# Re-timing the hand-over from attention to the MoE: first expert's gate/up matmuls split into two-tile pieces, PSUM banks reassigned, layernorm order changed

A Trainium2 kernel in raw Bass, reviewed for correctness before it was run.

## The reference

~~~python
import numpy as np
import jax
import jax.numpy as jnp
def _softmax(x, axis=-1):
    return jax.nn.softmax(x, axis=axis)
def _gelu(x):
    return jax.nn.gelu(x, approximate=True)
def _silu(x):
    return jax.nn.silu(x)
def _sigmoid(x):
    return jax.nn.sigmoid(x)
def _layernorm(x, axis=-1, eps=1e-05):
    m = jnp.mean(x, axis=axis, keepdims=True)
    v = jnp.var(x, axis=axis, keepdims=True)
    return (x - m) / jnp.sqrt(v + eps)
def _scatter_add(tgt, idx, src, axis=0):
    return tgt.at[idx].add(src)
def _segment_sum(src, seg, n):
    return jax.ops.segment_sum(src, seg, n)
kernel_name = 'mk_sandwich_d1_jaxref_r8_7ac624'
def setup_inputs(seed: int=0):
    np.random.seed(seed)
    _w = jnp.asarray
    def _L0_attn_setup():
        import jax, jax.numpy as jnp
        import numpy as np
        B, S, HID = (1, 256, 512)
        H, HK, D = (32, 8, 128)
        L = D // 4
        key = jax.random.key(seed)
        ks = jax.random.split(key, 7)
        s = 0.02
        return {'hidden_states': jax.random.normal(ks[0], (B, S, HID), jnp.float32), 'Wq': jax.random.normal(ks[1], (H * D, HID), jnp.float32) * s, 'Wk_down': jax.random.normal(ks[2], (HK * L, HID), jnp.float32) * s, 'Wv_down': jax.random.normal(ks[3], (HK * L, HID), jnp.float32) * s, 'Wk_up': jax.random.normal(ks[4], (HK * D, HK * L), jnp.float32) * s, 'Wv_up': jax.random.normal(ks[5], (HK * D, HK * L), jnp.float32) * s, 'Wo': jax.random.normal(ks[6], (HID, H * D), jnp.float32) * s}
    _L0_attn_in = _L0_attn_setup()
    def _L0_ffn_setup():
        import jax, jax.numpy as jnp
        import numpy as np
        HIDDEN = 512
        MOE_INTER = 128
        SHARED_INTER = 512
        NUM_EXPERTS = 16
        TOP_K = 2
        def _moe_forward(x, gate_w, w_gate_up, w_down, shared_w_gate_up, shared_w_down):
            orig_shape = x.shape
            x2 = x.reshape(-1, orig_shape[-1])
            gu_s = x2 @ shared_w_gate_up.T
            g_s, u_s = jnp.split(gu_s, 2, axis=-1)
            shared_out = jax.nn.silu(g_s) * u_s @ shared_w_down.T
            logits = x2 @ gate_w.T
            probs = jax.nn.softmax(logits, axis=-1)
            topk_vals, topk_idx = jax.lax.top_k(probs, TOP_K)
            topk_vals = topk_vals / jnp.sum(topk_vals, axis=-1, keepdims=True)
            combine = jnp.sum(jax.nn.one_hot(topk_idx, NUM_EXPERTS, dtype=x2.dtype) * topk_vals[..., None], axis=1)
            gu = jnp.einsum('th,eih->eti', x2, w_gate_up)
            g, u = jnp.split(gu, 2, axis=-1)
            act = jax.nn.silu(g) * u
            out_e = jnp.einsum('eti,ehi->eth', act, w_down)
            moe_out = jnp.einsum('eth,te->th', out_e, combine)
            return (moe_out + shared_out).reshape(orig_shape)
        key = jax.random.key(seed)
        ks = jax.random.split(key, 6)
        s = 0.02
        hidden_states = jax.random.normal(ks[0], (2, 256, HIDDEN), dtype=jnp.float32)
        gate_w = jax.random.normal(ks[1], (NUM_EXPERTS, HIDDEN), dtype=jnp.float32) * s
        w_gate_up = jax.random.normal(ks[2], (NUM_EXPERTS, 2 * MOE_INTER, HIDDEN), dtype=jnp.float32) * s
        w_down = jax.random.normal(ks[3], (NUM_EXPERTS, HIDDEN, MOE_INTER), dtype=jnp.float32) * s
        shared_w_gate_up = jax.random.normal(ks[4], (2 * SHARED_INTER, HIDDEN), dtype=jnp.float32) * s
        shared_w_down = jax.random.normal(ks[5], (HIDDEN, SHARED_INTER), dtype=jnp.float32) * s
        return {'hidden_states': hidden_states, 'gate_w': gate_w, 'w_gate_up': w_gate_up, 'w_down': w_down, 'shared_w_gate_up': shared_w_gate_up, 'shared_w_down': shared_w_down}
    _L0_ffn_in = _L0_ffn_setup()
    _d = {'L0_attn_hidden_states': _L0_attn_in['hidden_states'], 'L0_attn_Wq': _L0_attn_in['Wq'], 'L0_attn_Wk_down': _L0_attn_in['Wk_down'], 'L0_attn_Wv_down': _L0_attn_in['Wv_down'], 'L0_attn_Wk_up': _L0_attn_in['Wk_up'], 'L0_attn_Wv_up': _L0_attn_in['Wv_up'], 'L0_attn_Wo': _L0_attn_in['Wo'], 'L0_ffn_gate_w': _L0_ffn_in['gate_w'], 'L0_ffn_w_gate_up': _L0_ffn_in['w_gate_up'], 'L0_ffn_w_down': _L0_ffn_in['w_down'], 'L0_ffn_shared_w_gate_up': _L0_ffn_in['shared_w_gate_up'], 'L0_ffn_shared_w_down': _L0_ffn_in['shared_w_down']}
    _x0 = _d['L0_attn_hidden_states']
    _d['L0_attn_hidden_states'] = jax.random.normal(jax.random.fold_in(jax.random.key(seed), 1), (4, 256, 512), dtype=_x0.dtype)
    del _x0
    return _d
def reference(L0_attn_hidden_states, L0_attn_Wq, L0_attn_Wk_down, L0_attn_Wv_down, L0_attn_Wk_up, L0_attn_Wv_up, L0_attn_Wo, L0_ffn_gate_w, L0_ffn_w_gate_up, L0_ffn_w_down, L0_ffn_shared_w_gate_up, L0_ffn_shared_w_down):
    def _L0_attn_ref(hidden_states, Wq, Wk_down, Wv_down, Wk_up, Wv_up, Wo):
        import jax, jax.numpy as jnp
        import numpy as np
        B, S, HID = (1, 256, 512)
        H, HK, D = (32, 8, 128)
        L = D // 4
        b, s, _ = hidden_states.shape
        q = (hidden_states @ Wq.T).reshape(b, s, H, D).transpose(0, 2, 1, 3)
        kc = (hidden_states @ Wk_down.T).reshape(b, s, HK, L).transpose(0, 2, 1, 3)
        vc = (hidden_states @ Wv_down.T).reshape(b, s, HK, L).transpose(0, 2, 1, 3)
        lat = jnp.concatenate([kc, vc], axis=-1).reshape(b, s, HK * 2 * L)
        k_cmp, v_cmp = jnp.split(lat, 2, axis=-1)
        k = (k_cmp @ Wk_up.T).reshape(b, s, HK, D).transpose(0, 2, 1, 3)
        v = (v_cmp @ Wv_up.T).reshape(b, s, HK, D).transpose(0, 2, 1, 3)
        n_rep = H // HK
        k = jnp.repeat(k, n_rep, axis=1)
        v = jnp.repeat(v, n_rep, axis=1)
        scale = 1.0 / jnp.sqrt(jnp.asarray(D, hidden_states.dtype))
        scores = jnp.einsum('bhqd,bhkd->bhqk', q, k) * scale
        causal = jnp.tril(jnp.ones((s, s), dtype=bool))
        scores = jnp.where(causal, scores, jnp.asarray(-1000000000.0, scores.dtype))
        attn = jax.nn.softmax(scores, axis=-1)
        out = jnp.einsum('bhqk,bhkd->bhqd', attn, v)
        out = out.transpose(0, 2, 1, 3).reshape(b, s, H * D)
        return out @ Wo.T
    def _L0_ffn_ref(hidden_states, gate_w, w_gate_up, w_down, shared_w_gate_up, shared_w_down):
        import jax, jax.numpy as jnp
        import numpy as np
        HIDDEN = 512
        MOE_INTER = 128
        SHARED_INTER = 512
        NUM_EXPERTS = 16
        TOP_K = 2
        def _moe_forward(x, gate_w, w_gate_up, w_down, shared_w_gate_up, shared_w_down):
            orig_shape = x.shape
            x2 = x.reshape(-1, orig_shape[-1])
            gu_s = x2 @ shared_w_gate_up.T
            g_s, u_s = jnp.split(gu_s, 2, axis=-1)
            shared_out = jax.nn.silu(g_s) * u_s @ shared_w_down.T
            logits = x2 @ gate_w.T
            probs = jax.nn.softmax(logits, axis=-1)
            topk_vals, topk_idx = jax.lax.top_k(probs, TOP_K)
            topk_vals = topk_vals / jnp.sum(topk_vals, axis=-1, keepdims=True)
            combine = jnp.sum(jax.nn.one_hot(topk_idx, NUM_EXPERTS, dtype=x2.dtype) * topk_vals[..., None], axis=1)
            gu = jnp.einsum('th,eih->eti', x2, w_gate_up)
            g, u = jnp.split(gu, 2, axis=-1)
            act = jax.nn.silu(g) * u
            out_e = jnp.einsum('eti,ehi->eth', act, w_down)
            moe_out = jnp.einsum('eth,te->th', out_e, combine)
            return (moe_out + shared_out).reshape(orig_shape)
        return _moe_forward(hidden_states, gate_w, w_gate_up, w_down, shared_w_gate_up, shared_w_down)
    x = L0_attn_hidden_states
    x = x + _layernorm(_L0_attn_ref(_layernorm(x, axis=-1), L0_attn_Wq, L0_attn_Wk_down, L0_attn_Wv_down, L0_attn_Wk_up, L0_attn_Wv_up, L0_attn_Wo), axis=-1)
    x = x + _layernorm(_L0_ffn_ref(_layernorm(x, axis=-1), L0_ffn_gate_w, L0_ffn_w_gate_up, L0_ffn_w_down, L0_ffn_shared_w_gate_up, L0_ffn_shared_w_down), axis=-1)
    return x
_drawn_inputs = setup_inputs
def setup_inputs(seed=0):
    import zlib
    import numpy as np
    out = dict(_drawn_inputs(seed))
    spreads = {}
    factors = {}
    for name, (base, spread) in spreads.items():
        noise = np.random.default_rng([zlib.crc32(name.encode()), seed]).standard_normal(out[name].shape)
        drawn = base * np.exp(spread * noise) if base else spread * noise
        out[name] = jnp.asarray(drawn.astype(out[name].dtype))
    for name, factor in factors.items():
        out[name] = (out[name] * factor).astype(out[name].dtype)
    return out
~~~

## The kernel before

This version passed the check below.

Parts that the change does not touch are left out, as marked.

~~~python
from contextlib import ExitStack
import concourse.bass as bass
from concourse import mybir
ALU = mybir.AluOpType
ACT = mybir.ActivationFunctionType
AX_X = mybir.AxisListType.X
F32 = mybir.dt.float32
F32R = mybir.dt.float32r
P = 128
EPS = 1e-5
MASKED = -1e30
B, S, HID = 4, 256, 512
NG, HPG, D = 8, 4, 128
T = B * S
TILES = T // P
CH = HID // P
PAIR = 2 * S
STEPS = 8
NSTEP = NG * STEPS
QT = (slice(0, P), slice(P, 3 * P))
SMAX = 4
NE, INTER, SHARED = 16, 128, 512
NX = NE + SHARED // INTER
HALF = 512
UNITS = 2 * NX
def build_program(nc, x, w_lat, w_q, w_o, w_kv, w_gate, w_gu, w_dn, out):
# ... lines 27 to 29 left out
    with top:
        def sem(name):
            return top.enter_context(nc.semaphore(name))
        def allocate(stack):
            return lambda name, shape, dt=F32: stack.enter_context(nc.sbuf_tensor(name, shape, dt))
        psS = top.enter_context(nc.psum_tensor("psS", [P, 2, 512], F32))
        psT = top.enter_context(nc.psum_tensor("psT", [P, 2, 512], F32))
        psO = top.enter_context(nc.psum_tensor("psO", [P, 512], F32))
        psQ = top.enter_context(nc.psum_tensor("psQ", [P, 512], F32))
        psW = top.enter_context(nc.psum_tensor("psW", [P, 512], F32))
        psKV = top.enter_context(nc.psum_tensor("psKV", [P, 512], F32))
        bank_gate = [psS[:, 0, :], psS[:, 1, :]]
        bank_up = [psT[:, 0, :], psT[:, 1, :]]
        bank_down = [psO[:], psQ[:], psW[:], psKV[:]]
        bank_turn = [psS[:, t % 2, :] for t in range(TILES)]
        bank_turn += [psQ[:], psKV[:], psQ[:], psKV[:], psS[:, 1, :], psT[:, 1, :], psQ[:], psW[:]]
        bank_lat = [psT[:, 0, :], psT[:, 1, :], psO[:]]
        sb = allocate(top)
        ident = sb("ident", [P, P])
        mask = sb("mask", [P, 3 * P])
        zero = sb("zero", [P, 1])
        waiter = sb("waiter", [P, 4])
        xT_hi = sb("xT_hi", [P, CH, T], F32R)
        xT_lo = sb("xT_lo", [P, CH, T], F32R)
        acc = sb("acc", [P, TILES, HID])
# ... lines 55 to 207 left out
        comb_e_done = sem("comb_e_done")
        y_added_dve = sem("y_added_dve")
        y_added_pool = sem("y_added_pool")
        def fp(t):
            return t.bitcast(F32)
        def wait(eng, s, value):
            if not (isinstance(value, int) and value <= 0):
                eng.wait_ge(s, value)
        order = [("x", p) for p in range(4)]
        order += [(kind, p) for p in range(4) for kind in ("a", "b")]
        order += [("y", p) for p in range(4)]
        nth = {what: i for i, what in enumerate(order)}
        def groups(eng, body):
            body(0, True, False)
            with eng.Fori(1, NG - 1) as g:
                body(g, False, False)
            body(NG - 1, False, True)
        block = top.enter_context(nc.Block())
        @block.sync
        def _(sp):
            for i in range(4):
                sp.dma_start(x_in[:, 2 * i:2 * i + 2, :], x_tiles[:, 2 * i:2 * i + 2, :]).then_inc(x_in_landed[i], 16)
                if i == 1:
                    sp.dma_start(wl_raw[:], w_lat.rearrange("p (c n) -> p c n", c=CH)).then_inc(wl_landed, 16)
            def pieces(g, first, last):
                if first:
                    sp.dma_start(wkv[:], w_kv[0].rearrange("p (a c d) -> p a c d", a=2, c=2)).then_inc(wkv_landed, 16)
                kinds = ((w_q, wq_cut), (w_o, wo_cut))
                turns = [(h, kind) for h in range(HPG) for kind in range(2)]
                for h, kind in sorted(turns, key=lambda turn: turn[1]) if first else turns:
                    weights, cut = kinds[kind]
                    slot = 2 * (h % 2) + kind
                    if not (first and h < 2):
                        wait(sp, cut, 4 * g + h - 1)
                    sp.dma_start(raw[:, slot, :], weights[HPG * g + h]).then_inc(raw_landed[slot], 16)
                if not first:
                    wait(sp, kv_mm, 4 * g)
                    sp.dma_start(wkv[:], w_kv[g].rearrange("p (a c d) -> p a c d", a=2, c=2)).then_inc(wkv_landed, 16)
            groups(sp, pieces)
            for i in range(4):
                sp.wait_ge(q_mm, NSTEP if i else NSTEP - 2)
                sp.dma_start(x1[:, 2 * i:2 * i + 2, :], x_tiles[:, 2 * i:2 * i + 2, :]).then_inc(x1_landed[i], 16)
            sp.wait_ge(kv_mm, 4 * NG)
            sp.dma_start(w_g[:], w_gate.rearrange("p (c e) -> p c e", c=CH)).then_inc(gate_landed, 16)
            sp.wait_ge(o_mm, NSTEP - 4)
            def expert(e, j, first):
                if not first:
                    wait(sp, gu_cut, e - 1)
                sp.dma_start(gu_raw[j][:], w_gu[e].rearrange("p (c n) -> p c n", c=CH)).then_inc(gu_landed[j], 16)
                if not first:
                    wait(sp, dn_cut, e - 1)
                sp.dma_start(dn_raw[j][:], w_dn[e]).then_inc(dn_landed[j], 16)
            expert(0, 0, True)
            sp.wait_ge(pT_mm, NSTEP - 1)
            expert(1, 1, True)
            with sp.Fori(1, NX // 2) as pair:
# ... lines 264 to 273 left out
        def _(pool):
# ... lines 275 to 302 left out
            def cut_outputs(g, h, first):
# ... lines 304 to 312 left out
                nc.gpsimd.tensor_tensor(wo_lo[:, slot, h], src, fp(wo_hi[:, slot, h]),
                                        ALU.subtract).then_inc(wo_cut, 1)
            def cut(g, first, last):
                if not first:
                    for h in range(HPG):
# ... lines 318 to 327 left out
                for h in range(1, HPG):
                    cut_queries(0, h, True)
                nc.gpsimd.memset(acc[:], 0.0).then_inc(acc_zeroed, 1)
                for h in range(HPG):
                    cut_outputs(0, h, True)
            groups(pool, cut)
            def residual(p):
                pool.wait_ge(x1_landed[p], 16)
                for k in range(2):
                    t = 2 * p + k
                    pool.wait_ge(normed, 2 * nth["a", p] + k + 1)
                    nc.gpsimd.tensor_tensor(x1[:, t, :], x1[:, t, :], acc[:, t, :], ALU.add).then_inc(x1_added_pool, 1)
            def cut_gate_up(i, j, first):
                e = 2 * i + j
                wait(pool, gu_landed[j], 16 * i + 16)
                if not first:
                    wait(pool, u_mm, 2 * e - 2)
                round_to(gu_hi[j][:], gu_raw[j][:]).then_inc(gu_hi_done, 1)
                wait(pool, gu_hi_done, e + 1)
                nc.gpsimd.tensor_tensor(gu_lo[j][:], gu_raw[j][:], fp(gu_hi[j][:]), ALU.subtract).then_inc(gu_cut, 1)
            def cut_down(i, j, first):
                e = 2 * i + j
                wait(pool, dn_landed[j], 16 * i + 16)
                if not first:
                    wait(pool, d_mm, 8 * e - 8)
                round_to(dn_hi[j][:], dn_raw[j][:]).then_inc(dn_hi_done, 1)
                wait(pool, dn_hi_done, e + 1)
# ... lines 355 to 357 left out
            scale_and_shift(("b", 0))
            pool.wait_ge(o_mm, NSTEP - 4)
            cut_gate_up(0, 0, True)
            scale_and_shift(("a", 1))
            residual(1)
            pool.wait_ge(gate_landed, 16)
            round_to(w_g_cut[:, :, 0, :], w_g[:]).then_inc(gate_hi_done, 1)
            pool.wait_ge(gate_hi_done, 1)
            nc.gpsimd.tensor_tensor(w_g_cut[:, :, 1, :], w_g[:], fp(w_g_cut[:, :, 0, :]),
                                    ALU.subtract).then_inc(gate_cut, 1)
            scale_and_shift(("b", 1))
            scale_and_shift(("a", 2))
            cut_down(0, 0, True)
            for what in (("b", 2), ("a", 3), ("b", 3)):
                scale_and_shift(what)
            pool.wait_ge(score_mm, 2 * NSTEP)
            cut_gate_up(0, 1, True)
            cut_down(0, 1, True)
            with pool.Fori(1, NX // 2) as pair:
                for j in range(2):
                    cut_gate_up(pair, j, False)
                    cut_down(pair, j, False)
            for p in range(4):
# ... lines 381 to 385 left out
        def _(pe):
            def three(dst, hi_l, lo_l, hi_r, lo_r, start, stop):
                nc.tensor.matmul(dst, hi_l, hi_r, start=start, stop=False)
                nc.tensor.matmul(dst, hi_l, lo_r, start=False, stop=False)
                return nc.tensor.matmul(dst, lo_l, hi_r, start=False, stop=stop)
            def turn(i, src):
                for c in range(CH):
                    mm = nc.tensor.transpose(bank_turn[i][:, c * P:(c + 1) * P], src[:, c * P:(c + 1) * P], ident[:])
                mm.then_inc(turn_mm, 1)
            pe.wait_ge(consts_ready, 1)
            for t in range(4):
                pe.wait_ge(normed, t + 1)
                wait(pe, xT_lo_done, t - 1)
                turn(t, x_in[:, t, :])
            def latents(j):
                half, hp = j // 4, j % 4
                pe.wait_ge(xT_lo_done, 4 * half + 4)
                wait(pe, lat_even_done, 2 * (j - 2))
                wait(pe, lat_odd_done, 2 * (j - 2))
                rows = slice(hp * P, (hp + 1) * P)
                cols = slice(half * PAIR, (half + 1) * PAIR)
                for c in range(CH):
                    if j == 0:
                        pe.wait_ge(wl_lo_done, c + 1)
                    mm = three(bank_lat[j % 3], wl_hi[:, c, rows], wl_lo[:, c, rows],
                               xT_hi[:, c, cols], xT_lo[:, c, cols], c == 0, c == CH - 1)
                mm.then_inc(lat_mm, 1)
            for j in range(4):
                latents(j)
                t = 4 + j
                pe.wait_ge(normed, t + 1)
                wait(pe, xT_lo_done, t - 1)
                turn(t, x_in[:, t, :])
            def keys(u, par):
                for c in range(2):
                    mm = nc.tensor.matmul(psKV[:], wkv[:, 0, c, :], lat[:, c, par * PAIR:(par + 1) * PAIR],
                                          start=c == 0, stop=c == 1)
                mm.then_inc(kv_mm, 1)
            def values(u, par):
                for t in range(4):
# ... lines 426 to 436 left out
            def scores(n, l):
# ... lines 438 to 441 left out
                for j in range(2):
# ... lines 443 to 447 left out
                    mm = three(psS[:, j, P:3 * P], q_hi[par][:, h, b_in, :], q_lo[par][:, h, b_in, :],
                               k_hi[par][:, ks], k_lo[par][:, ks], True, True)
                    mm.then_inc(score_mm, 1)
            def turn_probs(n, l):
                wait(pe, prob_done, 4 * n + 4)
                wait(pe, pT_lo_done, n)
                p_sb = s_sb[l % 2]
                for j in range(2):
# ... lines 456 to 458 left out
                    mm = nc.tensor.transpose(psT[:, 1, j * P:(j + 1) * P], p_sb[:, j, 2 * P:3 * P], ident[:])
                mm.then_inc(pT_mm, 1)
            def attend(n, l):
                par, b_in = l // 4, l % 4 // 2
                wait(pe, pT_lo_done, n + 1)
                if l % 4 == 0:
                    wait(pe, kv_lo_done, n // 2 + 2 if isinstance(n, int) else n // 2 + 2)
                wait(pe, o_lo_done, n)
                v0, v1 = 2 * b_in, 2 * b_in + 1
                three(psO[:], v_hi[par][:, v0, :], v_lo[par][:, v0, :], pT_hi[:, 0:512], pT_lo[:, 0:512], True, False)
                late = psO[:].rearrange("p (j q) -> p j q", j=2)[:, :, P:2 * P]
                mm = three(late, v_hi[par][:, v1, :], v_lo[par][:, v1, :],
                           pT_hi[:, 512:768].rearrange("p (j q) -> p j q", j=2),
                           pT_lo[:, 512:768].rearrange("p (j q) -> p j q", j=2), False, True)
                mm.then_inc(o_mm, 1)
            def project(m, lm, slot, bank=None):
                b_in, tt = lm % 4 // 2, lm % 2
                wait(pe, o_lo_done, m - tt + 2)
                if bank is None:
                    bank = psW[:]
                    wait(pe, w_added, m)
                for h in range(HPG):
                    at = slice(tt * P, (tt + 1) * P)
                    mm = three(bank, o_hi[:, b_in, h, at], o_lo[:, b_in, h, at],
                               wo_hi[:, slot, h, :], wo_lo[:, slot, h, :], h == 0, h == HPG - 1)
                mm.then_inc(w_mm, 1)
            pe.wait_ge(wkv_landed, 16)
            pe.wait_ge(lat_even_done, 8)
# ... lines 487 to 494 left out
                    values(0, 0)
                if h == 1:
                    scores(0, 0)
                if h > 1:
                    latents(2 + h)
            latents(6)
            latents(7)
            pe.wait_ge(lat_even_done, 16)
            pe.wait_ge(lat_odd_done, 16)
            def turn_x1(t):
                pe.wait_ge(normed, 2 * nth["b", t // 2] + t % 2 + 1)
                bank_read, count = ((q_lo_done, NSTEP), (kv_lo_done, 4 * NG), (xT_lo_done, TILES + 1),
                                    (xT_lo_done, TILES + 2), (score_max, SMAX * NSTEP), (pT_lo_done, NSTEP),
                                    (xT_lo_done, TILES + 3), (w_added, NSTEP))[t]
                pe.wait_ge(bank_read, count)
                turn(TILES + t, xn[:, t % 4, :])
            def steps(g, first, last):
                for l in range(STEPS):
                    n = STEPS * g + l
                    par, s = l // 4, l % 4
                    if not (last and l == STEPS - 1):
                        scores(n + 1, (l + 1) % STEPS)
                    turn_probs(n, l)
# ... lines 518 to 525 left out
                            (keys if s == 0 else values)(None, 1 - par)
                    if not (first and l < 2):
                        lm = (l - 2) % STEPS
                        if l == 2:
                            wait(pe, wo_cut, 4 * g + 4)
                        project(n - 2, lm, (g if l >= 2 else g + 1) % 2)
                    if last and l == 6:
                        turn_x1(0)
                        turn_x1(1)
                    attend(n, l)
            groups(pe, steps)
            project(NSTEP - 2, 6, (NG - 1) % 2)
            pe.wait_ge(pT_lo_done, NSTEP)
            project(NSTEP - 1, 7, (NG - 1) % 2, psT[:, 0, :])
            def logits_by_expert(th):
                if th == 0:
                    pe.wait_ge(gate_cut, 1)
                    pe.wait_ge(o_lo_done, NSTEP)
                else:
                    pe.wait_ge(by_expert_done, th)
                cols = slice(th * HALF, (th + 1) * HALF)
                for c in range(CH):
                    weights = w_g_cut[:, c, :, :].rearrange("p a e -> p (a e)")
                    nc.tensor.matmul(psO[0:2 * NE, :], weights, xT_hi[:, c, cols], start=c == 0, stop=False)
                    mm = nc.tensor.matmul(psO[0:2 * NE, :], weights, xT_lo[:, c, cols], start=False, stop=c == CH - 1)
                mm.then_inc(by_expert_mm, 1)
            def logits_by_token(th):
                pe.wait_ge(by_expert_done, th + 1)
                if th == 0:
                    pe.wait_ge(xT_lo_done, TILES + 4)
                for t in range(4 * th, 4 * th + 4):
                    for part in range(2):
                        mm = nc.tensor.matmul(psKV[:, t * NE:(t + 1) * NE], by_expert[:, t * P:(t + 1) * P],
                                              ident[0:2 * NE, part * NE:(part + 1) * NE],
                                              start=part == 0, stop=part == 1)
                mm.then_inc(router_mm, 1)
            def gate(w, e, th, j, first):
                if th == 0:
                    wait(pe, gu_cut, e + 1)
                if not first:
                    wait(pe, silu_done, w - 1)
                cols = slice(th * HALF, (th + 1) * HALF)
                for c in range(CH):
                    mm = three(bank_gate[th], gu_hi[j][:, c, 0:P], gu_lo[j][:, c, 0:P],
                               xT_hi[:, c, cols], xT_lo[:, c, cols], c == 0, c == CH - 1)
                mm.then_inc(g_mm, 1)
            def up(w, th, j, first):
                if not first:
                    wait(pe, hid_done, w - 1)
                cols = slice(th * HALF, (th + 1) * HALF)
                for c in range(CH):
                    mm = three(bank_up[th], gu_hi[j][:, c, P:2 * P], gu_lo[j][:, c, P:2 * P],
                               xT_hi[:, c, cols], xT_lo[:, c, cols], c == 0, c == CH - 1)
                mm.then_inc(u_mm, 1)
            def down(w, e, th, j, first):
                wait(pe, hid_lo_done, w + 1)
                if th == 0:
                    wait(pe, dn_cut, e + 1)
                for i in range(4):
                    if not first:
                        wait(pe, d_added, 4 * w + i - 3)
                    elif w == 0 and i == 0:
                        pe.wait_ge(by_expert_done, 2)
                    elif w == 0 and i == 3:
                        pe.wait_ge(router_step, 2)
                    at = slice(i * P, (i + 1) * P)
                    three(bank_down[i], hid_hi[th][:, at], hid_lo[th][:, at], dn_hi[j][:], dn_lo[j][:],
                          True, True).then_inc(d_mm, 1)
            turn_x1(2)
            turn_x1(3)
            pe.wait_ge(xT_lo_done, TILES + 4)
            logits_by_expert(0)
            pe.wait_ge(score_max, SMAX * NSTEP)
            gate(0, 0, 0, 0, True)
            turn_x1(4)
            turn_x1(5)
            logits_by_token(0)
            pe.wait_ge(w_added, NSTEP)
            up(0, 0, 0, True)
            turn_x1(6)
            turn_x1(7)
            pe.wait_ge(xT_lo_done, 2 * TILES)
            logits_by_expert(1)
            gate(1, 0, 1, 0, True)
            logits_by_token(1)
            up(1, 1, 0, True)
            def pair_units(i, first):
                for j in range(2):
                    for th in range(2):
                        w = 4 * i + 2 * j + th
                        if not (first and w < 2):
                            gate(w, 2 * i + j, th, j, False)
                            up(w, th, j, False)
                        if not (first and j == 0 and th == 0):
                            pj, pth = (j, 0) if th == 1 else (1 - j, 1)
                            down(w - 1, 2 * i + j - (1 - th), pth, pj, first and j == 0)
            pair_units(0, True)
            with pe.Fori(1, NX // 2) as i:
                pair_units(i, False)
            down(UNITS - 1, NX - 1, 1, 1, False)
        @block.vector
        def _(dve):
            def stats(what, src):
                i, t = nth[what], 2 * what[1]
                for k in range(2):
# ... lines 631 to 637 left out
                nc.vector.tensor_scalar(neg_mean[:, t:t + 2], mean_var[:, t:t + 2, 0], -1.0, None,
                                        ALU.mult).then_inc(veps_done, 1)
            def turned(i):
                t = i % TILES
                dve.wait_ge(xT_hi_done, i + 1)
                nc.vector.tensor_tensor(xT_lo[:, :, t * P:(t + 1) * P],
                                        bank_turn[i].rearrange("p (c q) -> p c q", c=CH),
                                        fp(xT_hi[:, :, t * P:(t + 1) * P]), ALU.subtract).then_inc(xT_lo_done, 1)
            def latent_low(c):
                dve.wait_ge(wl_hi_done, c + 1)
# ... lines 648 to 662 left out
            x_stats(3)
            def latents(j, e, copy):
                half, hp = j // 4, j % 4
                src = bank_lat[j % 3][64 * e:64 * e + 64, :].rearrange("p (b t c r) -> p r c b t", b=2, t=32, c=4)
# ... lines 667 to 701 left out
            def normalise_probs(n, l):
# ... lines 703 to 705 left out
                for i in range(4):
                    p = s_sb[l % 2][:, i // 2, QT[i % 2]]
                    nc.vector.tensor_scalar(p, p, rinv[:, l % 2, i:i + 1], None, ALU.mult).then_inc(prob_done, 1)
            dve.wait_ge(consts_ready, 3)
            k_low(1, 0)
# ... lines 711 to 721 left out
            dve.wait_ge(acc_zeroed, 1)
            def attn_stats(p):
                dve.wait_ge(w_added, NSTEP - 8 + 2 * p + 2)
                stats(("a", p), acc)
            def residual(p):
                dve.wait_ge(x1_landed[p], 16)
                for k in range(2):
                    t = 2 * p + k
                    dve.wait_ge(normed, 2 * nth["a", p] + k + 1)
                    nc.vector.tensor_tensor(x1[:, t, :], x1[:, t, :], acc[:, t, :], ALU.add).then_inc(x1_added_dve, 1)
            def x1_stats(p):
                if p < 2:
                    dve.wait_ge(x1_added_pool, 2 * p + 2)
                else:
                    dve.wait_ge(x1_added_dve, 2 * p - 2)
                stats(("b", p), x1)
            def add_tile(m, lm, bank=None):
                wait(dve, w_mm, m + 1)
                nc.vector.tensor_tensor(acc[:, lm, :], acc[:, lm, :], psW[:] if bank is None else bank,
                                        ALU.add).then_inc(w_added, 1)
            def steps(g, first, last):
                for l in range(STEPS):
# ... lines 744 to 748 left out
                    nc.vector.tensor_tensor(pT_lo[:], psT[:].rearrange("p a b -> p (a b)")[:, 0:768], fp(pT_hi[:]),
                                            ALU.subtract).then_inc(pT_lo_done, 1)
                    if not (last and par == 1):
                        q_low(n + 5, 1 - par, s)
                        if s == 0:
                            k_low(4 * g + 2 * par + 3, 1 - par)
                        if s == 1:
                            v_low(4 * g + 2 * par + 4, 1 - par)
                    if last:
                        if l == 4:
                            attn_stats(0)
                        if l == 5:
                            x1_stats(0)
                        if l == 6:
                            attn_stats(1)
                        if l == 7:
                            turned(TILES)
                            turned(TILES + 1)
                            x1_stats(1)
                    if not (last and l == STEPS - 1):
                        normalise_probs(n + 1, (l + 1) % STEPS)
                    if not (first and l < 2):
                        add_tile(n - 2, (l - 2) % STEPS)
                    wait(dve, o_hi_done, n + 1)
                    b_in, hp = s // 2, l % 2
                    nc.vector.tensor_tensor(o_lo[:, b_in, 2 * hp:2 * hp + 2, :],
                                            psO[:].rearrange("p (j q) -> p j q", j=2),
                                            fp(o_hi[:, b_in, 2 * hp:2 * hp + 2, :]), ALU.subtract).then_inc(o_lo_done, 1)
            groups(dve, steps)
            attn_stats(2)
            residual(2)
            add_tile(NSTEP - 2, 6)
            x1_stats(2)
            add_tile(NSTEP - 1, 7, psT[:, 0, :])
            attn_stats(3)
            turned(TILES + 2)
            turned(TILES + 3)
            residual(3)
            x1_stats(3)
            turned(TILES + 4)
            turned(TILES + 5)
            turned(TILES + 6)
            turned(TILES + 7)
            def hidden(w, th):
                wait(dve, silu_done, w + 1)
                wait(dve, u_mm, w + 1)
                nc.vector.tensor_tensor(hid[th][:], silu[th][:], bank_up[th], ALU.mult).then_inc(hid_done, 1)
                wait(dve, hid_hi_done, w + 1)
                nc.vector.tensor_tensor(hid_lo[th][:], hid[th][:], fp(hid_hi[th][:]),
                                        ALU.subtract).then_inc(hid_lo_done, 1)
            hidden(0, 0)
            done = [0]
            def then(ins):
                done[0] += 1
                ins.then_inc(router_step, 1)
                dve.wait_ge(router_step, done[0])
            def spread(t):
                return t[:].rearrange("p (t a) -> p t a", a=1).to_broadcast([P, TILES, NE])
            dve.wait_ge(router_mm, 2)
            logits = psKV[:, 0:TILES * NE].rearrange("p (t e) -> p t e", t=TILES)
            then(nc.vector.tensor_reduce(top1[:], logits, AX_X, ALU.max))
            then(nc.vector.tensor_tensor(probs[:], logits, spread(top1), ALU.subtract))
            nc.vector.memset(comb[:, NE:NX, :], 1.0).then_inc(router_step, 1)
            done[0] += 1
            for e in range(NE):
                nc.vector.memset(rank[:, :, e:e + 1], float(NE - e)).then_inc(router_step, 1)
            done[0] += NE
            dve.wait_ge(router_exp, 1)
            then(nc.vector.tensor_reduce(tsum[:], probs[:], AX_X, ALU.add))
# ... lines 818 to 833 left out
            def add_down(w, th, j, first):
                for i in range(4):
                    t = 4 * th + i
                    wait(dve, d_mm, 4 * w + i + 1)
                    if first:
                        nc.vector.tensor_scalar(acc2[:, t, :], bank_down[i], comb_e[:, j, t:t + 1], None,
                                                ALU.mult).then_inc(d_added, 1)
                        continue
                    wait(dve, d_added, 4 * w + i - 7)
                    nc.vector.scalar_tensor_tensor(out=acc2[:, t, :], in0=bank_down[i], scalar=comb_e[:, j, t:t + 1],
                                                   in1=acc2[:, t, :], op0=ALU.mult, op1=ALU.add).then_inc(d_added, 1)
            def pair_units(i, first):
                for j in range(2):
                    for th in range(2):
                        w = 4 * i + 2 * j + th
                        if not (first and w == 0):
                            hidden(w, th)
                        if not (first and j == 0 and th == 0):
                            pj, pth = (j, 0) if th == 1 else (1 - j, 1)
                            if pth == 0:
                                wait(dve, comb_e_done, 2 * i + j + 1)
                            add_down(w - 1, pth, pj, first and w <= 2)
                        if th == 0:
                            nc.vector.tensor_copy(comb_e[:, j, :].rearrange("p (a t) -> p a t", a=1),
                                                  comb[:, bass.ds(2 * i + j, 1), :]).then_inc(comb_e_done, 1)
            pair_units(0, True)
# ... lines 860 to 870 left out
        def _(act):
            def copy(dst, src):
                return nc.scalar.activation(dst, src, ACT.Copy)
            def normalise(what, dst, src):
                act.wait_ge(shift_done, nth[what] + 1)
                for k in range(2):
                    t = 2 * what[1] + k
                    nc.scalar.activation(dst[:, t % dst.shape[1], :], src[:, t, :], ACT.Identity,
                                         scale=rstd[:, t:t + 1], bias=shift[:, t:t + 1]).then_inc(normed, 1)
            def turned(i):
                t = i % TILES
                act.wait_ge(turn_mm, i + 1)
                copy(xT_hi[:, :, t * P:(t + 1) * P],
                     bank_turn[i].rearrange("p (c q) -> p c q", c=CH)).then_inc(xT_hi_done, 1)
            def even_latents(j):
                act.wait_ge(lat_mm, j + 1)
                half, hp = j // 4, j % 4
                src = bank_lat[j % 3][0:64, :].rearrange("p (b t c r) -> p r c b t", b=2, t=32, c=4)
                for r in range(2):
                    dst = lat[64 * r:64 * r + 64, :, half * PAIR:(half + 1) * PAIR].rearrange(
                        "p c (b t) -> p c b t", b=2)[:, :, :, 2 * hp * 32:2 * hp * 32 + 32]
                    copy(dst, src[:, r]).then_inc(lat_even_done, 1)
            def latent_high(c):
                copy(wl_hi[:, c, :], wl_raw[:, c, :]).then_inc(wl_hi_done, 1)
            normalise(("x", 0), x_in, x_in)
            normalise(("x", 1), x_in, x_in)
            turned(0)
            turned(1)
            act.wait_ge(wl_landed, 16)
            latent_high(0)
            turned(2)
# ... lines 902 to 909 left out
            def k_high(count, par):
                wait(act, kv_mm, count)
                copy(k_first[par][:], psKV[:].rearrange("p (b t k) -> p b t k", b=2, t=2)[:, :, 0, :])
                copy(k_hi[par][:], psKV[:]).then_inc(kv_hi_done, 1)
            def v_high(count, par):
                wait(act, kv_mm, count)
                copy(v_hi[par][:].rearrange("p t d -> p (t d)"), psKV[:]).then_inc(kv_hi_done, 1)
            def q_high(count, par, h):
                wait(act, q_mm, count)
                tiles = psQ[:].rearrange("p (b t q) -> p b t q", b=2, t=2)
                copy(q_first[par][:, h], tiles[:, :, 0, :])
                copy(q_hi[par][:, h], tiles[:, :, 1, :]).then_inc(q_hi_done, 1)
            def exponentials(n, l):
                wait(act, nmax_done, n + 1)
                for i in range(4):
                    p = s_sb[l % 2][:, i // 2, QT[i % 2]]
# ... lines 926 to 938 left out
            def steps(g, first, last):
                for l in range(STEPS):
                    n = STEPS * g + l
                    par, s = l // 4, l % 4
                    wait(act, pT_mm, n + 1)
                    wait(act, o_mm, n)
                    copy(pT_hi[:], psT[:].rearrange("p a b -> p (a b)")[:, 0:768]).then_inc(pT_hi_done, 1)
                    if not (last and l == STEPS - 1):
                        exponentials(n + 1, (l + 1) % STEPS)
                    if not (last and par == 1):
# ... lines 949 to 951 left out
                        if s == 1:
                            v_high(4 * g + 2 * par + 4, 1 - par)
                    wait(act, o_mm, n + 1)
                    b_in, hp = s // 2, l % 2
                    if not (first and l < 4):
                        wait(act, w_mm, n - 2 if hp == 0 else n - 3)
                    copy(o_hi[:, b_in, 2 * hp:2 * hp + 2, :],
                         psO[:].rearrange("p (j q) -> p j q", j=2)).then_inc(o_hi_done, 1)
                    if last and l == 4:
                        normalise(("a", 0), acc, acc)
                    if last and l == 5:
                        normalise(("b", 0), xn, x1)
                    if last and l == 6:
                        normalise(("a", 1), acc, acc)
                        turned(TILES)
                        turned(TILES + 1)
                    if last and l == 7:
                        normalise(("b", 1), xn, x1)
            groups(act, steps)
            def by_expert_copy(th):
                act.wait_ge(by_expert_mm, th + 1)
                copy(by_expert[:, th * HALF:(th + 1) * HALF], psO[0:2 * NE, :]).then_inc(by_expert_done, 1)
            normalise(("a", 2), acc, acc)
            turned(TILES + 2)
            turned(TILES + 3)
            by_expert_copy(0)
            normalise(("b", 2), xn, x1)
            normalise(("a", 3), acc, acc)
            turned(TILES + 4)
            turned(TILES + 5)
            act.wait_ge(g_mm, 1)
            nc.scalar.activation(silu[0][:], bank_gate[0], ACT.Silu).then_inc(silu_done, 1)
            normalise(("b", 3), xn, x1)
            turned(TILES + 6)
            turned(TILES + 7)
            by_expert_copy(1)
            def unit(w, th):
                if not (isinstance(w, int) and w == 0):
                    wait(act, g_mm, w + 1)
                    wait(act, hid_done, w - 1)
                    nc.scalar.activation(silu[th][:], bank_gate[th], ACT.Silu).then_inc(silu_done, 1)
                wait(act, hid_done, w + 1)
                wait(act, d_mm, 4 * w - 4)
                copy(hid_hi[th][:], hid[th][:]).then_inc(hid_hi_done, 1)
            unit(0, 0)
            act.wait_ge(router_step, 2)
            nc.scalar.activation(probs[:], probs[:], ACT.Exp).then_inc(router_exp, 1)
            for w in range(1, 4):
                unit(w, w % 2)
            with act.Fori(1, NX // 2) as i:
                for w in range(4):
                    unit(4 * i + w, w % 2)
            for p in range(4):
                normalise(("y", p), acc2, acc2)
def kernel(L0_attn_hidden_states, L0_attn_Wq, L0_attn_Wk_down, L0_attn_Wv_down, L0_attn_Wk_up, L0_attn_Wv_up,
           L0_attn_Wo, L0_ffn_gate_w, L0_ffn_w_gate_up, L0_ffn_w_down, L0_ffn_shared_w_gate_up,
           L0_ffn_shared_w_down):
    import numpy as _np
    import concourse.bacc as _bacc
    from concourse import mybir as _mybir
    from concourse.bass_utils import run_bass_kernel_spmd as _run
# ... lines 1013 to 1033 left out
    args = [nc.dram_tensor(n, a.shape, _mybir.dt.from_np(a.dtype), kind="ExternalInput").ap()
            for n, a in arrays.items()]
    args.append(nc.dram_tensor("out", (T, HID), _mybir.dt.float32, kind="ExternalOutput").ap())
# ... lines 1037 to 1040 left out
~~~

## The change

The change fills idle TensorE time where the last attention steps meet the feed-forward part. Expert 0's gate and up projections are cut into 256-token pieces that start as soon as two transposed tiles of the normalised residual exist, the first before the last `attend`. The PSUM banks for the late transposes, the first up result and the router logits are moved to suit. The a/b layernorms of the last two pairs are reordered, and silu and hidden work for unit 0 is pulled forward between them.

~~~diff
--- before.py
+++ after.py
@@ -41,9 +41,12 @@
         bank_gate = [psS[:, 0, :], psS[:, 1, :]]
         bank_up = [psT[:, 0, :], psT[:, 1, :]]
         bank_down = [psO[:], psQ[:], psW[:], psKV[:]]
         bank_turn = [psS[:, t % 2, :] for t in range(TILES)]
-        bank_turn += [psQ[:], psKV[:], psQ[:], psKV[:], psS[:, 1, :], psT[:, 1, :], psQ[:], psW[:]]
+        bank_turn += [psQ[:], psKV[:], psQ[:], psKV[:], psT[:, 1, :], psQ[:], psKV[:], psW[:]]
+        bank_first_up = psS[:, 1, :]
+        bank_last_tile = psT[:, 0, :]
+        bank_logits = psT[:, 0, :]
         bank_lat = [psT[:, 0, :], psT[:, 1, :], psO[:]]
         sb = allocate(top)
         ident = sb("ident", [P, P])
         mask = sb("mask", [P, 3 * P])
@@ -213,9 +216,9 @@
         def wait(eng, s, value):
             if not (isinstance(value, int) and value <= 0):
                 eng.wait_ge(s, value)
         order = [("x", p) for p in range(4)]
-        order += [(kind, p) for p in range(4) for kind in ("a", "b")]
+        order += [("a", 0), ("b", 0), ("a", 1), ("b", 1), ("a", 2), ("a", 3), ("b", 2), ("b", 3)]
         order += [("y", p) for p in range(4)]
         nth = {what: i for i, what in enumerate(order)}
         def groups(eng, body):
             body(0, True, False)
@@ -367,9 +370,9 @@
                                     ALU.subtract).then_inc(gate_cut, 1)
             scale_and_shift(("b", 1))
             scale_and_shift(("a", 2))
             cut_down(0, 0, True)
-            for what in (("b", 2), ("a", 3), ("b", 3)):
+            for what in (("a", 3), ("b", 2), ("b", 3)):
                 scale_and_shift(what)
             pool.wait_ge(score_mm, 2 * NSTEP)
             cut_gate_up(0, 1, True)
             cut_down(0, 1, True)
@@ -500,13 +503,20 @@
             latents(6)
             latents(7)
             pe.wait_ge(lat_even_done, 16)
             pe.wait_ge(lat_odd_done, 16)
+            def gate_up_tiles(part, bank, p):
+                cols, at = slice(p * 2 * P, (p + 1) * 2 * P), slice(p % 2 * 2 * P, (p % 2 + 1) * 2 * P)
+                weights = slice(part * P, (part + 1) * P)
+                for c in range(CH):
+                    mm = three(bank[:, at], gu_hi[0][:, c, weights], gu_lo[0][:, c, weights],
+                               xT_hi[:, c, cols], xT_lo[:, c, cols], c == 0, c == CH - 1)
+                return mm
             def turn_x1(t):
                 pe.wait_ge(normed, 2 * nth["b", t // 2] + t % 2 + 1)
                 bank_read, count = ((q_lo_done, NSTEP), (kv_lo_done, 4 * NG), (xT_lo_done, TILES + 1),
-                                    (xT_lo_done, TILES + 2), (score_max, SMAX * NSTEP), (pT_lo_done, NSTEP),
-                                    (xT_lo_done, TILES + 3), (w_added, NSTEP))[t]
+                                    (xT_lo_done, TILES + 2), (pT_lo_done, NSTEP), (xT_lo_done, TILES + 3),
+                                    (xT_lo_done, TILES + 4), (w_added, NSTEP))[t]
                 pe.wait_ge(bank_read, count)
                 turn(TILES + t, xn[:, t % 4, :])
             def steps(g, first, last):
                 for l in range(STEPS):
@@ -531,13 +541,21 @@
                         project(n - 2, lm, (g if l >= 2 else g + 1) % 2)
                     if last and l == 6:
                         turn_x1(0)
                         turn_x1(1)
+                    if last and l == 7:
+                        pe.wait_ge(score_max, SMAX * NSTEP)
+                        pe.wait_ge(xT_lo_done, TILES + 2)
+                        pe.wait_ge(gu_cut, 1)
+                        gate_up_tiles(0, bank_gate[0], 0)
                     attend(n, l)
             groups(pe, steps)
+            gate_up_tiles(1, bank_first_up, 0)
             project(NSTEP - 2, 6, (NG - 1) % 2)
+            turn_x1(2)
+            turn_x1(3)
             pe.wait_ge(pT_lo_done, NSTEP)
-            project(NSTEP - 1, 7, (NG - 1) % 2, psT[:, 0, :])
+            project(NSTEP - 1, 7, (NG - 1) % 2, bank_last_tile)
             def logits_by_expert(th):
                 if th == 0:
                     pe.wait_ge(gate_cut, 1)
                     pe.wait_ge(o_lo_done, NSTEP)
@@ -551,12 +569,12 @@
                 mm.then_inc(by_expert_mm, 1)
             def logits_by_token(th):
                 pe.wait_ge(by_expert_done, th + 1)
                 if th == 0:
-                    pe.wait_ge(xT_lo_done, TILES + 4)
+                    pe.wait_ge(w_added, NSTEP)
                 for t in range(4 * th, 4 * th + 4):
                     for part in range(2):
-                        mm = nc.tensor.matmul(psKV[:, t * NE:(t + 1) * NE], by_expert[:, t * P:(t + 1) * P],
+                        mm = nc.tensor.matmul(bank_logits[:, t * NE:(t + 1) * NE], by_expert[:, t * P:(t + 1) * P],
                                               ident[0:2 * NE, part * NE:(part + 1) * NE],
                                               start=part == 0, stop=part == 1)
                 mm.then_inc(router_mm, 1)
             def gate(w, e, th, j, first):
@@ -585,37 +603,37 @@
                     if not first:
                         wait(pe, d_added, 4 * w + i - 3)
                     elif w == 0 and i == 0:
                         pe.wait_ge(by_expert_done, 2)
-                    elif w == 0 and i == 3:
-                        pe.wait_ge(router_step, 2)
                     at = slice(i * P, (i + 1) * P)
                     three(bank_down[i], hid_hi[th][:, at], hid_lo[th][:, at], dn_hi[j][:], dn_lo[j][:],
                           True, True).then_inc(d_mm, 1)
-            turn_x1(2)
-            turn_x1(3)
             pe.wait_ge(xT_lo_done, TILES + 4)
+            gate_up_tiles(0, bank_gate[0], 1).then_inc(g_mm, 1)
+            gate_up_tiles(1, bank_first_up, 1).then_inc(u_mm, 1)
             logits_by_expert(0)
-            pe.wait_ge(score_max, SMAX * NSTEP)
-            gate(0, 0, 0, 0, True)
+            logits_by_token(0)
             turn_x1(4)
             turn_x1(5)
-            logits_by_token(0)
-            pe.wait_ge(w_added, NSTEP)
-            up(0, 0, 0, True)
+            pe.wait_ge(xT_lo_done, TILES + 6)
+            pe.wait_ge(hid_done, 1)
+            gate_up_tiles(0, bank_gate[1], 2)
             turn_x1(6)
+            gate_up_tiles(1, bank_up[1], 2)
             turn_x1(7)
             pe.wait_ge(xT_lo_done, 2 * TILES)
             logits_by_expert(1)
-            gate(1, 0, 1, 0, True)
+            gate_up_tiles(0, bank_gate[1], 3).then_inc(g_mm, 1)
             logits_by_token(1)
-            up(1, 1, 0, True)
+            gate_up_tiles(1, bank_up[1], 3).then_inc(u_mm, 1)
             def pair_units(i, first):
                 for j in range(2):
                     for th in range(2):
                         w = 4 * i + 2 * j + th
                         if not (first and w < 2):
                             gate(w, 2 * i + j, th, j, False)
+                            if first and w == 2:
+                                pe.wait_ge(router_step, 2)
                             up(w, th, j, False)
                         if not (first and j == 0 and th == 0):
                             pj, pth = (j, 0) if th == 1 else (1 - j, 1)
                             down(w - 1, 2 * i + j - (1 - th), pth, pj, first and j == 0)
@@ -760,53 +778,54 @@
                         if l == 5:
                             x1_stats(0)
                         if l == 6:
                             attn_stats(1)
-                        if l == 7:
-                            turned(TILES)
-                            turned(TILES + 1)
-                            x1_stats(1)
                     if not (last and l == STEPS - 1):
                         normalise_probs(n + 1, (l + 1) % STEPS)
                     if not (first and l < 2):
                         add_tile(n - 2, (l - 2) % STEPS)
+                    if last and l == 7:
+                        x1_stats(1)
                     wait(dve, o_hi_done, n + 1)
                     b_in, hp = s // 2, l % 2
                     nc.vector.tensor_tensor(o_lo[:, b_in, 2 * hp:2 * hp + 2, :],
                                             psO[:].rearrange("p (j q) -> p j q", j=2),
                                             fp(o_hi[:, b_in, 2 * hp:2 * hp + 2, :]), ALU.subtract).then_inc(o_lo_done, 1)
+                    if last and l == 6:
+                        turned(TILES)
+                        turned(TILES + 1)
             groups(dve, steps)
             attn_stats(2)
+            add_tile(NSTEP - 2, 6)
             residual(2)
-            add_tile(NSTEP - 2, 6)
-            x1_stats(2)
-            add_tile(NSTEP - 1, 7, psT[:, 0, :])
-            attn_stats(3)
             turned(TILES + 2)
             turned(TILES + 3)
-            residual(3)
-            x1_stats(3)
-            turned(TILES + 4)
-            turned(TILES + 5)
-            turned(TILES + 6)
-            turned(TILES + 7)
-            def hidden(w, th):
+            add_tile(NSTEP - 1, 7, bank_last_tile)
+            attn_stats(3)
+            x1_stats(2)
+            def hidden(w, th, bank):
                 wait(dve, silu_done, w + 1)
                 wait(dve, u_mm, w + 1)
-                nc.vector.tensor_tensor(hid[th][:], silu[th][:], bank_up[th], ALU.mult).then_inc(hid_done, 1)
+                nc.vector.tensor_tensor(hid[th][:], silu[th][:], bank, ALU.mult).then_inc(hid_done, 1)
+            def hidden_low(w, th):
                 wait(dve, hid_hi_done, w + 1)
                 nc.vector.tensor_tensor(hid_lo[th][:], hid[th][:], fp(hid_hi[th][:]),
                                         ALU.subtract).then_inc(hid_lo_done, 1)
-            hidden(0, 0)
+            hidden(0, 0, bank_first_up)
+            residual(3)
+            x1_stats(3)
+            hidden_low(0, 0)
+            for t in range(4, TILES):
+                turned(TILES + t)
             done = [0]
             def then(ins):
                 done[0] += 1
                 ins.then_inc(router_step, 1)
                 dve.wait_ge(router_step, done[0])
             def spread(t):
                 return t[:].rearrange("p (t a) -> p t a", a=1).to_broadcast([P, TILES, NE])
             dve.wait_ge(router_mm, 2)
-            logits = psKV[:, 0:TILES * NE].rearrange("p (t e) -> p t e", t=TILES)
+            logits = bank_logits[:, 0:TILES * NE].rearrange("p (t e) -> p t e", t=TILES)
             then(nc.vector.tensor_reduce(top1[:], logits, AX_X, ALU.max))
             then(nc.vector.tensor_tensor(probs[:], logits, spread(top1), ALU.subtract))
             nc.vector.memset(comb[:, NE:NX, :], 1.0).then_inc(router_step, 1)
             done[0] += 1
@@ -846,9 +865,10 @@
                 for j in range(2):
                     for th in range(2):
                         w = 4 * i + 2 * j + th
                         if not (first and w == 0):
-                            hidden(w, th)
+                            hidden(w, th, bank_up[th])
+                            hidden_low(w, th)
                         if not (first and j == 0 and th == 0):
                             pj, pth = (j, 0) if th == 1 else (1 - j, 1)
                             if pth == 0:
                                 wait(dve, comb_e_done, 2 * i + j + 1)
@@ -961,47 +981,48 @@
                         normalise(("a", 0), acc, acc)
                     if last and l == 5:
                         normalise(("b", 0), xn, x1)
                     if last and l == 6:
-                        normalise(("a", 1), acc, acc)
                         turned(TILES)
                         turned(TILES + 1)
+                        normalise(("a", 1), acc, acc)
                     if last and l == 7:
                         normalise(("b", 1), xn, x1)
             groups(act, steps)
             def by_expert_copy(th):
                 act.wait_ge(by_expert_mm, th + 1)
                 copy(by_expert[:, th * HALF:(th + 1) * HALF], psO[0:2 * NE, :]).then_inc(by_expert_done, 1)
+            def silu_gate(w, th):
+                wait(act, g_mm, w + 1)
+                wait(act, hid_done, w - 1)
+                nc.scalar.activation(silu[th][:], bank_gate[th], ACT.Silu).then_inc(silu_done, 1)
+            def hidden_high(w, th):
+                wait(act, hid_done, w + 1)
+                wait(act, d_mm, 4 * w - 4)
+                copy(hid_hi[th][:], hid[th][:]).then_inc(hid_hi_done, 1)
             normalise(("a", 2), acc, acc)
             turned(TILES + 2)
             turned(TILES + 3)
+            silu_gate(0, 0)
+            normalise(("a", 3), acc, acc)
             by_expert_copy(0)
             normalise(("b", 2), xn, x1)
-            normalise(("a", 3), acc, acc)
+            hidden_high(0, 0)
             turned(TILES + 4)
             turned(TILES + 5)
-            act.wait_ge(g_mm, 1)
-            nc.scalar.activation(silu[0][:], bank_gate[0], ACT.Silu).then_inc(silu_done, 1)
             normalise(("b", 3), xn, x1)
             turned(TILES + 6)
             turned(TILES + 7)
             by_expert_copy(1)
-            def unit(w, th):
-                if not (isinstance(w, int) and w == 0):
-                    wait(act, g_mm, w + 1)
-                    wait(act, hid_done, w - 1)
-                    nc.scalar.activation(silu[th][:], bank_gate[th], ACT.Silu).then_inc(silu_done, 1)
-                wait(act, hid_done, w + 1)
-                wait(act, d_mm, 4 * w - 4)
-                copy(hid_hi[th][:], hid[th][:]).then_inc(hid_hi_done, 1)
-            unit(0, 0)
             act.wait_ge(router_step, 2)
             nc.scalar.activation(probs[:], probs[:], ACT.Exp).then_inc(router_exp, 1)
             for w in range(1, 4):
-                unit(w, w % 2)
+                silu_gate(w, w % 2)
+                hidden_high(w, w % 2)
             with act.Fori(1, NX // 2) as i:
                 for w in range(4):
-                    unit(4 * i + w, w % 2)
+                    silu_gate(4 * i + w, w % 2)
+                    hidden_high(4 * i + w, w % 2)
             for p in range(4):
                 normalise(("y", p), acc2, acc2)
 def kernel(L0_attn_hidden_states, L0_attn_Wq, L0_attn_Wk_down, L0_attn_Wv_down, L0_attn_Wk_up, L0_attn_Wv_up,
            L0_attn_Wo, L0_ffn_gate_w, L0_ffn_w_gate_up, L0_ffn_w_down, L0_ffn_shared_w_gate_up,
~~~

## The check

The check is the build for the chip, then a run in the instruction-level simulator with its race detector on. The run must end, and the outputs must be finite and agree with the reference within bounds. The ways it can end:

A. it passes
B. a data race: two accesses to the same memory (SBUF, PSUM or DRAM) that nothing orders, a PSUM bank conflict among them
C. a semaphore race: a wait that different increments can meet, or an increment or clear that is not ordered with a wait and can change what the wait sees
D. deadlock or hang: instructions wait on each other for ever, whether the build finds the cycle, the simulator stops, or the run times out
E. NaN or inf turns up in an output or on the way
F. wrong values: finite, but they differ from the reference by more than the check allows
G. a read of memory that was never written or still holds another tile's data, or an access out of bounds
H. the build refuses the kernel: no space, an operand or instruction that the hardware rules do not allow, or a check of the builder such as low-precision accumulation
I. the chip stops the program with an error

## The review, before the run

**Order table.** `nth` is now a2=8, a3=9, b2=10, b3=11.
- DVE issues `attn_stats(2)`, `attn_stats(3)`, `x1_stats(2)`, `x1_stats(3)`. Pool runs a2, a3, b2, b3. ACT normalises in the same order.
- `normed` therefore reaches 18, 20, 22, 24. `turn_x1(4)` waits 21, `turn_x1(6)` waits 23 and `residual(3)` waits 19 and 20. All fit.
- The `mean_var` and `shift` columns of pair 2 are rewritten by b2 only after `residual(2)` has waited for `normed` of a2. Pair 3 does the same through a3.

**psS0/psS1, early gate/up.**
- The first piece is issued after `score_max >= 256` and after `turn_probs(63)`. The latter needs `prob_done >= 256`, so DVE and ACT have finished the last scores.
- Its inputs are covered by `xT_lo_done >= 10` and `gu_cut >= 1`.
- The second piece starts a new group in the other 256 columns. By the Trainium skill's PSUM page, this clears bits but not data. The first group is already closed, and `scores` already uses the same pattern.
- `g_mm` and `u_mm` rise only on the second piece, so silu and `hidden` see all 512 columns.
- psS1 changes from first up to gate 1 behind `pe.wait_ge(hid_done, 1)`.

**psT0.**
- `project(63)` writes after `pT_lo_done >= 64`, and `add_tile` reads it.
- Logits follow `w_added >= 64`. The next writer is `up(2)`, behind `router_step >= 2`, when both logit reads are done.
- DVE waits for each of those two steps before the memsets, so the value 2 is unambiguous.

**psT1.** `turn_x1(4)` waits `pT_lo_done >= 64`. `gate_up_tiles(1, bank_up[1], 2)` comes after `xT_lo_done >= 14`, and tile 12's read makes it 13.

**psQ, psKV, psW.**
- Tiles 8, 10 and 13 use psQ with waits `q_lo_done`, 9 and 11.
- Tiles 9, 11 and 14 use psKV with waits `kv_lo_done`, 10 and 12.
- Tile 15 uses psW with `w_added >= 64`.
- `down(0)` no longer needs a router wait for psKV. PE has passed `xT_lo_done >= 16`, and logits have left that bank.

**Deadlock, last group.**
- PE's new wait before `attend(63)` needs DVE `turned(8)` and `turned(9)` at the end of l=6. Those need ACT's copies after `o_hi(62)`, which need PE's transposes before `attend(62)`. None depends on l=7.
- `gu_cut >= 1` needs b0 (l=5), `o_mm >= 60` and the DMA.
- `x1_stats(1)` at l=7 needs pool `residual(1)`, which needs ACT a1, now after the two copies at l=6. No cycle.

**Deadlock, after the loop.**
- DVE `turned(10)` and `turned(11)` precede `add_tile(63)`. PE issues those transposes before `project(63)`, needing only b1.
- `by_expert_copy(0)` waits for a3, which needs `add_tile(63)`. PE issued that project earlier.
- `hidden_low(0,0)` needs ACT `hidden_high(0,0)`, which follows b2, and b2's stats are earlier on DVE. b3 needs only `x1_stats(3)`, also earlier than `turned(12)`.

**Counts.** Unit 0 and unit 1 each still add one to `g_mm`, `u_mm`, `silu_done`, `hid_done`, `hid_hi_done` and `hid_lo_done`. Pool's `2 * e - 2` and the loop waits keep their meaning.

**xn.** b2 writes slots 0–1 after ACT saw `turn_mm` 10, and b3 writes slots 2–3 after 12. Safe.

**xT.** Tiles 8 and up overwrite columns only after all queries (`q_lo_done >= 64`). Each piece reads only finished tiles: 10, 12, 14 and 16.

**Shapes and numerics.** Slices are 256 wide, inside one bank. The sum order per column is unchanged.

**Least trust.** `silu[0]`, `hid[0]`, `hid_hi[0]` and `hid_lo[0]` are now written earlier, and their allocation is not shown. If they share bytes with attention buffers, `g_mm >= 1` and `u_mm >= 1` come after `project(63)` in PE order, which covers those. Only an overlay of `hid*` on `xn` would break. That is unlikely, since `xn` lives across the hand-over.

Chances: A 0.86, B 0.06, C 0.01, D 0.03, E 0.005, F 0.02, G 0.005, H 0.01, I 0.
Forecast: A.

## The result

The version passed the check.

## Which parts matter

Each of these was run through the same check:

- the change without its part at lines 589 to 618 (from `elif w == 0 and i == 3:`) of the kernel before: failed with a data race ("PsumBankConflict: PSUM bank conflict (core 0): Activation READ(psQ) and the earlier PE WRITE(psQ) both use PSUM bank 5, partitions 0-31, and nothing orders them: the earlier instruction is PE instruction #3148 and engine Activation is only synchronized with PE instructions through #3128. Two engines may not access one 2048-byte PSUM bank within the same 32-partition quadrant at the same time, reads included and whether or not their bytes overlap (here partitions 0-127 on PE and 0-127 on Activation): the bank is one single-ported RAM per partition and the")
- the change without its part at lines 974 to 1003 (from `normalise(("a", 2), acc, acc)`) of the kernel before: deadlocked ("DeadlockException: Deadlock detected! / simulate(): machine quiescent with 27 timeline(s) still parked — deadlock: /   core 0 I-2459: parked on SemWait { wait: SyncWait { sync_type: semaphore, id: 133, ant_name: Some("xT_lo_done"), wait_mode: sem_ge_imm, wait_value: Some(14), wait_reg: None }, receive_overhead_ns: 12 }")

## Why

The bare pass says only that the parts fit together. The two runs with a part left out show two of those fits directly. The rest is read from the code.

**ACT order after the loop (decided by a run).** With the ACT part left out, the run deadlocks with a wait for `xT_lo_done >= 14` parked. In the code as printed, only PE's `pe.wait_ge(xT_lo_done, TILES + 6)` asks for 14.

The code order in that run is as follows.
- PE has this wait before `turn_x1(6)`.
- DVE has `hidden_low(0, 0)` before the loop `turned(TILES + t)`.
- ACT, in its old order, has `turned(TILES + 6)` before `unit(0, 0)`, which holds the `hid_hi` copy.

So PE waits for DVE's `turned(12)` and `turned(13)`. DVE waits in `hidden_low` for `hid_hi_done >= 1`. ACT, which holds that copy, waits in `turned(14)` for `turn_mm >= 15`, which only PE's `turn_x1(6)` gives.

The new ACT order breaks the ring. `hidden_high(0, 0)` stands before `turned(TILES + 4)` and needs only `hid_done >= 1`, which DVE gives in `hidden(0, 0, bank_first_up)`.

**Tiles 10 and 11 in psQ and psKV (decided by a run).** The change issues `turn_x1(2)` and `turn_x1(3)` before `project(NSTEP - 1, ...)` and removes them from their old place. With the removing part left out, PE transposes both tiles twice.

The second `turn_x1(2)` waits for `xT_lo_done >= 9`, already true, and nothing makes it wait for ACT's read of the first copy. The tool names exactly an ACT read and a PE write of psQ. The numbers 3128 and 3148 fit 4 transposes, 12 matmuls and 4 transposes after the first tile 10, if waits are not numbered; that is a count, not something the tool states.

**psT0.** It takes the last projection, then the logits, then `up(2)`.
- `logits_by_token(0)` waits for `w_added >= 64`, so `add_tile(63)` has read the projection. The old wait, `xT_lo_done >= 12`, no longer covers that read, because DVE runs `turned(11)` before `add_tile(63)`. As far as the printed lines show, the `by_expert_done >= 1` wait in front of it follows the read too: ACT's `by_expert_copy(0)` stands behind a3, whose stats wait for `w_added >= 64` (not run).
- `up(2)` comes after `pe.wait_ge(router_step, 2)`, and both DVE reads of the logits are done by then.

**psS0 and psS1.** The first piece follows `score_max >= 256`. `g_mm` and `u_mm` rise only on the second piece, so silu and `hidden` read full 512-column results. psS1 changes from first up to second gate behind `pe.wait_ge(hid_done, 1)`. The `xT_lo_done >= 14` wait just before it already gives that order here, since DVE runs `hidden(0, 0, bank_first_up)` and `hidden_low(0, 0)` before `turned(13)` (not run).

**The wait before `attend(63)`.** PE waits for `xT_lo_done >= 10`. DVE does `turned(8)` and `turned(9)` at the end of l=6, and ACT copies them at l=6. Had DVE done them after its l=7 `o_lo`, that step would need `o_hi_done >= 64`, hence `o_mm >= 64`, hence `attend(63)` itself: a deadlock (not run).

**Layernorm order.** `order`, Pool, DVE stats and ACT all run a2, a3, b2, b3, so `normed` reaches 18, 20, 22 and 24 with the meaning each waiter expects.

**Weights.** Expert 0's `gu_hi[0]` is first overwritten at e = 2, behind `u_mm >= 2`, which follows the last piece.

**Not settled.** No run drops a single wait, so which waits are strictly needed is not shown by a run. The allocation of `silu`, `hid` and `hid_hi` is left out above; that their earlier writes touch nothing live rests on the clean run. No run shows the change in run time.

## On a chip

The pass covers ordering and values as the simulator models them. The Trainium skill's PSUM page says a same-bank, same-quadrant collision on silicon raises an error and that `first_mm` clears the written-bits of the whole bank in the quadrants it writes, but not the data; the two-piece groups in psS and psT1 rely on the second point. Nothing shown runs this kernel on a chip or measures whether it is faster.

## The review in hindsight

The forecast was right. The deciding step was the trace after the loop: "`hidden_low(0,0)` needs ACT `hidden_high(0,0)`, which follows b2, and b2's stats are earlier on DVE." That is the link whose absence deadlocked the run without the ACT part. The review also listed the psQ users with the waits 9 and 11, which hold only if each tile is transposed once.

One step was stronger than its support: "Only an overlay of `hid*` on `xn` would break." The argument given, that `g_mm >= 1` and `u_mm >= 1` come after `project(63)` in PE order, covers attention buffers last used by PE before that point. It does not cover every buffer that ACT, DVE or Pool still uses between the new and the old place of these writes, and the allocation lines are left out. The clean run closes this, not the argument.

## What to carry to other kernels

When work is pulled forward on several engines, write out each engine's queue in order and look for a ring: a wait on one engine whose increment sits behind a wait on another, and so on back. Here leaving ACT in its old order, with the `hid_hi` copy behind `turned(14)`, closed a ring over three engines. A wait that names the bank's previous reader protects one reuse only, so when a producer is moved, make sure the old call is gone, since a second call passes the same wait at once. When a bank gets a new sequence of tenants, check that each new writer is ordered after every reader of the tenant just before.
